# A change to a kernel

A Trainium2 kernel in raw Bass. Each change is traced through the code before it is run; then its result is given, and at the end why.

## The inputs

From the reference program:

~~~python
kernel_name = 'mk_vit_tower_cls_d1_tok_img256_r4_d1f86f'
~~~

The reference program's inputs, by name, type and shape:

~~~text
x: float32 [64, 64, 64, 1]
cls_tok: float32 [1, 1, 64]
L0_tok_p_w: float32 [3, 32]
L0_tok_p_b: float32 [32]
L0_tok_fw1: float32 [4, 32, 32, 12, 12, 2]
L0_tok_fw2: float32 [4, 32, 32, 12, 12, 2]
L0_tok_w_w: float32 [4, 32, 32]
L0_tok_w_b: float32 [4, 32]
L0_tok_bn_g: float32 [4, 32]
L0_tok_bn_b: float32 [4, 32]
L0_tok_q_w: float32 [32, 1]
L0_tok_q_b: float32 [1]
L0_attn_kln_weight: float32 [8, 1, 8]
L0_attn_kln_bias: float32 [8, 1, 8]
L0_attn_vln_weight: float32 [8, 1, 8]
L0_attn_vln_bias: float32 [8, 1, 8]
L0_ffn_router_w: float32 [8, 64]
L0_ffn_w1: float32 [8, 64, 64]
L0_ffn_b1: float32 [8, 64]
L0_ffn_w2: float32 [8, 64, 64]
L0_ffn_b2: float32 [8, 64]
~~~

## The kernel

This version passes the check below. Parts that the changes do not touch are left out, as marked.

~~~python
import numpy as np
import concourse.bass as bass
from concourse import mybir
from contextlib import ExitStack
BATCH, SIDE, CHANNELS, LAYERS = 64, 64, 32, 4
KX_HALF, KY = 12, 12
KX = 2 * KX_HALF
POSITIONS = SIDE * SIDE
QUAD = 4
QUADS = BATCH // QUAD
PAIRS = QUADS // 2
FEATURE_ROWS = 3
BN_EPS = 1e-5
HEADS, HEAD_DIM = 8, 8
DIM = HEADS * HEAD_DIM
EXPERTS = 8
TOKENS = SIDE + 1
LN_EPS = 1e-5
SLOTS = BATCH // 2 + 1
# ... lines 20 to 25 left out
    for half in range(2):
# ... lines 27 to 66 left out
def tower_kernel(nc, images, p_rows, p_cols, mode_w, conv_w, layer_cols, q_cols, cls_tok, head_rows,
# ... lines 68 to 74 left out
    half_d = nc.dram_tensor("half_inverse", [KY * 2, 4, 16, BATCH * CHANNELS], fp32, kind="Internal").ap()
    tok_d = nc.dram_tensor("token_maps", [BATCH, 8, 512], fp32, kind="Internal").ap()
    ctx = ExitStack()
    with ctx:
        def sem(name):
            return ctx.enter_context(nc.semaphore(name))
        def sems(name, n=2):
            return [sem(f"{name}{i}") for i in range(n)]
# ... lines 83 to 94 left out
        ps = ctx.enter_context(nc.psum_tensor("ps", [128, 8, 512], fp32))
        top = [0]
# ... lines 97 to 99 left out
        def view(at, n):
            if at + n <= 2 * POSITIONS:
                return inputs[:, at:at + n]
            if at + n <= AT_ARENA:
                return modes_region[:, at - 2 * POSITIONS:at - 2 * POSITIONS + n]
            return arena[:, at - AT_ARENA:at - AT_ARENA + n]
        at_in = take(2 * POSITIONS)
        at_modes = take(MODES)
        at_map = take(2 * POSITIONS)
# ... lines 109 to 111 left out
        at_img = take(POSITIONS)
        at_half = take(2 * 2048)
        vin = [view(at_in + s * POSITIONS, POSITIONS) for s in range(2)]
        vmap = [view(at_map + s * POSITIONS, POSITIONS) for s in range(2)]
# ... lines 116 to 155 left out
        estage = [view(take(128), 128) for _ in range(2)]
        mv = view(take(2), 2)
        tiny = view(take(8), 8)
        sc, sh = view(take(1), 1), view(take(1), 1)
# ... lines 160 to 166 stand in the diff
        layer_in = sem("layer_in")
        t_ready = sem("t_ready")
        t_prod = sem("t_prod")
        e_copied = sems("e_copied")
        f_in = sems("f_in")
        f_high, f_low = sem("f_high"), sem("f_low")
        t_split = sem("t_split")
        r_copied = sems("r_copied")
        g_high, g_low = sem("g_high"), sem("g_low")
        ld = [sems("ld_a"), sems("ld_b")]
        relu_done = sem("relu_done")
        transposed = sem("transposed")
        dft_full = sem("dft_full")
        part_a, part_v = sem("part_a"), sem("part_v")
        xs_full = sem("xs_full")
        modes_a, modes_v = sem("modes_a"), sem("modes_v")
        w_in = sems("w_in", 4)
        signed = sem("signed")
        mix_full = sems("mix_full")
        mix_ev = sems("mix_ev")
        mix_st = sems("mix_st")
        kx_in = sems("kx_in")
        ix_full = sems("ix_full")
        ix_ev = sems("ix_ev")
        ix_st = sems("ix_st")
        g_in = sems("g_in")
        out_full = sems("out_full")
        out_ev = sems("out_ev")
        stat_done = sems("stat_done")
        map_st = sems("map_st")
        bn_v, bn_p, bn_s = sem("bn_v"), sem("bn_p"), sem("bn_s")
        bn_ready = sem("bn_ready")
        vchain = sem("vchain")
        proj_full, proj_ev, proj_st = sems("proj_full"), sems("proj_ev"), sems("proj_st")
        passed = sem("passed")
        from_one = [dft_full, xs_full, modes_a, modes_v, *out_ev, *stat_done, *map_st, *proj_ev, *proj_st]
        def past(n):
            return n + 1
        at_tail = at_small - 4 * SLOTS - 3 * SLOTS * HEADS
        COLS = SLOTS * DIM
        MAPS = (BATCH // 2) * DIM
        TCOLS = SLOTS * 128
        tok = lambda n=COLS: view(take(n), n)
        as_slots = lambda t: t.rearrange("p (s d) -> p s d", d=DIM)
        as_heads = lambda t: t.rearrange("p (g d) -> p g d", d=HEAD_DIM)
        bf16 = mybir.dt.bfloat16
        top[0] = at_modes
        h0, n1, dev, sq, kk, vk, hsum = (tok() for _ in range(7))
        hrows = view(take(256), 256)
        router = view(take(EXPERTS), EXPERTS)
        w1 = view(take(512), 512)
        w2 = view(take(256), 256).rearrange("p (e d) -> p e d", d=DIM)
        b1 = view(take(4), 4)
        b2 = view(take(DIM), DIM)
        picks = view(take(512), 512)
# ... lines 222 to 228 stand in the diff
        assert top[0] <= at_tail
        h1, n2 = kk, vk
        outt = view(at_modes + 4 * COLS, 2048 + 128)
        top[0] = 0
# ... lines 233 to 235 left out
        n2r = take_r(TCOLS)
        w1h, w1l, rth, rtl = take_r(512), take_r(512), take_r(EXPERTS), take_r(EXPERTS)
        kvm = hid[1][:, 0:4096]
        kvc = view(take(DIM), DIM)
        clst = view(take(DIM), DIM)
        assert top[0] <= at_modes
        comb3 = h0[:, 1320:2112].rearrange("p (s e) -> p s e", e=24)
        s1, s2, s3, s4 = (view(at_tail + SLOTS * i, SLOTS) for i in range(4))
        g1, g2, g3 = (view(at_tail + 4 * SLOTS + SLOTS * HEADS * i, SLOTS * HEADS) for i in range(3))
        tok_in = sem("tok_in")
        ln_sum, ln_root = sem("ln_sum"), sem("ln_root")
        n1_ready, kv_ready = sem("n1_ready"), sem("kv_ready")
        n2_ready = sem("n2_ready")
        job_full = sems("job_full")
        job_ev = sems("job_ev")
        tok_st = sem("tok_st")
# ... lines 252 to 268 stand in the diff
        def wait_full(eng, k):
            eng.wait_ge(job_full[k % 2], k // 2 + 1)
        def wait_evacuated(eng, k):
            eng.wait_ge(job_ev[k % 2], k // 2 + 1)
        def sync_constants(sp):
            sp.dma_start(as_slots(h0)[:, BATCH // 2, :], cls_tok.broadcast_to([128, DIM])).then_inc(tok_in, 16)
            sp.dma_start(hrows.rearrange("p (a d) -> p a d", a=4),
                         head_rows.unsqueeze(0).broadcast_to([128, 4, DIM])).then_inc(tok_in, 16)
            for i in range(2):
                rows = slice(64 * i, 64 * i + 64)
                sp.dma_start(router[rows], router_t).then_inc(tok_in, 16)
                sp.dma_start(w1[rows].rearrange("p (e f) -> p e f", e=EXPERTS), w1_t).then_inc(tok_in, 16)
            sp.dma_start(w2, w2_rows).then_inc(tok_in, 16)
            sp.dma_start(b1, b1_cols).then_inc(tok_in, 16)
# ... lines 283 to 293 stand in the diff
            for i in range(2):
                sp.wait_ge(out_ready, i + 1)
                for e in range(2):
                    sp.dma_start(out[32 * i + e:32 * i + 32:2, 1:TOKENS, :].rearrange("s t d -> t s d"),
                                 o[64 * e:64 * e + 64, 16 * i:16 * i + 16, :]).then_inc(stored, 16)
            sp.wait_ge(out_ready, 3)
            sp.dma_start(out[:, 0, :], o[0:BATCH, BATCH // 2, :]).then_inc(stored, 16)
# ... lines 301 to 309 stand in the diff
                    .then_inc(ln_root, 1)
            else:
                nc.scalar.activation(g3[:, hd], g2[:, hd], ACT.Sqrt, bias=0.0, scale=1.0 / (HEAD_DIM - 1))\
                    .then_inc(ln_root, 1)
        def scalar_tokens(act):
            def evac(k, dst, rows, width):
                wait_full(act, k)
# ... lines 317 to 330 stand in the diff
            nc.scalar.activation(g2, g1, ACT.Exp).then_inc(exp_out, 1)
            def gelu(p):
                for i, (at, n) in enumerate(PARTS):
                    k = up_job(p, i)
                    wait_full(act, k)
                    src = ps[:, bank(k):bank(k) + 4, :].rearrange("p b n -> p (b n)")[:, 0:n]
                    nc.scalar.activation(hid[p][:, at:at + n], src, ACT.Gelu, bias=b1[:, p:p + 1])\
                        .then_inc(job_ev[k % 2], 1)
            for p in range(EXPERTS // 2 - 1):
                gelu(p)
            for i, (at, n) in enumerate(PARTS):
                evac(J_CT + i, combt[0:24, at:at + n], 24, n).then_inc(job_ev[(J_CT + i) % 2], 1)
            gelu(EXPERTS // 2 - 1)
            evac(J_OUT, outt[:, 0:2048], 128, 2048).then_inc(job_ev[J_OUT % 2], 1)
            evac(J_OUT + 1, outt[0:64, 2048:2176], 64, 128).then_inc(job_ev[(J_OUT + 1) % 2], 1)
        def tensor_tokens(pe):
            def begin(k):
                pe.wait_ge(job_ev[k % 2], k // 2)
            def cols(k, rows, width):
                return ps[rows, bank(k):bank(k) + 4, :].rearrange("p b n -> p (b n)")[:, 0:width]
            def turn(k, tiles, source, rows):
                begin(k)
                for i, t in enumerate(tiles):
                    last = nc.tensor.transpose(cols(k, rows, 2048)[:, 128 * i:128 * i + 128], source[:, t, :],
                                               ident)
                last.then_inc(job_full[k % 2], 1)
            groups = (range(0, 16), range(16, 32), range(32, 33))
            low, high = slice(0, 64), slice(64, 128)
# ... lines 359 to 368 stand in the diff
                             stop=True).then_inc(job_full[J_KVC % 2], 1)
            for e, k in ((0, J_KV), (1, J_KV2)):
                begin(k)
                rows = slice(64 * e, 64 * e + 64)
                for t in range(BATCH // 2):
                    last = nc.tensor.matmul(cols(k, low, 2048)[:, 64 * t:64 * t + 64], k3[rows, t, :],
                                            v3[rows, t, :], start=True, stop=True)
                last.then_inc(job_full[k % 2], 1)
            wait_evacuated(pe, J_KV)
            wait_evacuated(pe, J_KV2)
            for k, tiles in ((J_ATT, groups[0]), (J_ATT2, groups[1])):
                begin(k)
                for i, t in enumerate(tiles):
# ... lines 382 to 386 left out
                last.then_inc(job_full[k % 2], 1)
            begin(J_CLS)
            for b in range(BATCH):
# ... lines 390 to 392 left out
            last.then_inc(job_full[J_CLS % 2], 1)
            wait_evacuated(pe, J_CLS)
            begin(J_CLST)
# ... lines 396 to 402 stand in the diff
                        last = nc.tensor.matmul(cols(k, rows, 2048)[:, 128 * j:128 * j + 128], as_slots(n2)[:, t, :],
                                                ident, start=True, stop=True)
                last.then_inc(job_full[k % 2], 1)
# ... lines 406 to 408 left out
            begin(J_LOG)
            for t in range(SLOTS):
                for i, part in enumerate((rth, rtl)):
                    last = nc.tensor.matmul(cols(J_LOG, slice(0, 128), 264)[:, 8 * t:8 * t + 8],
                                            n2r[:, 128 * t:128 * t + 128], part, start=(i == 0), stop=(i == 1))
            last.then_inc(job_full[J_LOG % 2], 1)
            def up(p):
                for i, (at, n) in enumerate(PARTS):
                    k = up_job(p, i)
                    begin(k)
                    for j, part in enumerate((w1h, w1l)):
                        for c in range(0, n, 512):
                            w = min(512, n - c)
                            last = nc.tensor.matmul(ps[:, bank(k) + c // 512, 0:w], part[:, 128 * p:128 * p + 128],
                                                    n2r[:, at + c:at + c + w], start=(j == 0), stop=(j == 1))
                    last.then_inc(job_full[k % 2], 1)
            for p in range(EXPERTS // 2 - 1):
                up(p)
            pe.wait_ge(split_ready, 1)
            for i, tiles in enumerate(groups):
                turn(J_CT + i, tiles, comb3, slice(0, 24))
# ... lines 430 to 457 stand in the diff
                                           outt[:, 128 * c:128 * c + 128], ident)
            last.then_inc(job_full[(J_OUT + 2) % 2], 1)
            begin(J_OUT + 3)
            nc.tensor.transpose(cols(J_OUT + 3, slice(0, 128), 64), outt[0:64, 2048:2176], ident[0:64, 0:64])\
                .then_inc(job_full[(J_OUT + 3) % 2], 1)
        def vector_first_norms(dve, link, a, n, k):
            sl, hd = spans(a, n)
            at = slice(DIM * a, DIM * (a + n))
            x3, d3, q3 = (as_slots(t)[:, sl, :] for t in (h0, dev, sq))
            wide = lambda t: t[:, sl].unsqueeze(2).broadcast_to([128, n, DIM])
            link(nc.vector.reduce_sum(s1[:, sl], x3, AX.X))
            link(nc.vector.tensor_scalar(s4[:, sl], s1[:, sl], 1.0 / DIM, None, ALU.mult))
            link(nc.vector.tensor_tensor(d3, x3, wide(s4), ALU.subtract))
            link(nc.vector.tensor_tensor(sq[:, at], dev[:, at], dev[:, at], ALU.mult))
            nc.vector.reduce_sum(s2[:, sl], q3, AX.X).then_inc(ln_sum, 1)
            dve.wait_ge(ln_root, k)
            link(nc.vector.reciprocal(s4[:, sl], s3[:, sl]))
            link(nc.vector.tensor_tensor(as_slots(n1)[:, sl, :], d3, wide(s4), ALU.mult))
            nc.vector.tensor_tensor(hsum[:, at], h0[:, at], n1[:, at], ALU.add).then_inc(n1_ready, 1)
            n3, d3, q3 = (as_heads(t)[:, hd, :] for t in (n1, dev, sq))
            wide = lambda t: t[:, hd].unsqueeze(2).broadcast_to([128, n * HEADS, HEAD_DIM])
            link(nc.vector.reduce_sum(g1[:, hd], n3, AX.X))
            link(nc.vector.tensor_scalar(g2[:, hd], g1[:, hd], 1.0 / HEAD_DIM, None, ALU.mult))
            link(nc.vector.tensor_tensor(d3, n3, wide(g2), ALU.subtract))
            link(nc.vector.tensor_tensor(sq[:, at], dev[:, at], dev[:, at], ALU.mult))
            nc.vector.reduce_sum(g2[:, hd], q3, AX.X).then_inc(ln_sum, 1)
            dve.wait_ge(ln_root, k + 1)
            link(nc.vector.tensor_scalar(g1[:, hd], g3[:, hd], LN_EPS, None, ALU.add))
            link(nc.vector.reciprocal(g2[:, hd], g1[:, hd]))
            link(nc.vector.tensor_tensor(q3, d3, wide(g2), ALU.mult))
            row = lambda i: hrows[:, 64 * i:64 * i + 64].unsqueeze(1).broadcast_to([128, n, DIM])
            k3, v3, q3 = (as_slots(t)[:, sl, :] for t in (kk, vk, sq))
            link(nc.vector.tensor_tensor(k3, q3, row(0), ALU.mult))
            nc.vector.tensor_tensor(v3, q3, row(2), ALU.mult)
            link(nc.vector.tensor_tensor(k3, k3, row(1), ALU.add))
            last = nc.vector.tensor_tensor(v3, v3, row(3), ALU.add)
            if a == BATCH // 2:
                link(last)
                last = nc.vector.tensor_scalar(vk[:, MAPS:COLS], vk[:, MAPS:COLS], 1.0 / 64, None, ALU.mult)
            last.then_inc(kv_ready, 1)
        def vector_chain(dve, links):
            def link(ins):
                links[0] += 1
# ... lines 501 to 510 stand in the diff
            for whole, high, low in ((w1, w1h, w1l), (router, rth, rtl)):
                nc.vector.tensor_copy(high, whole).then_inc(parted, 1)
                dve.wait_ge(parted, 1 if whole is w1 else 3)
                nc.vector.tensor_tensor(low, whole, high.bitcast(fp32), ALU.subtract).then_inc(parted, 1)
            heads = lambda n: head_mask[0:64].unsqueeze(1).broadcast_to([64, n, DIM])
            wait_full(dve, J_KVC)
            link(nc.vector.tensor_tensor(kvc[0:64], ps[0:64, bank(J_KVC), 0:64], head_mask[0:64], ALU.mult))
            dve.sem_inc(job_ev[J_KVC % 2], 1)
            for k, at in ((J_KV, 0), (J_KV2, 2048)):
                wait_full(dve, k)
                src = ps[0:64, bank(k):bank(k) + 4, :].rearrange("p b (i d) -> p (b i) d", d=DIM)
                dst = kvm[0:64, at:at + 2048].rearrange("p (i d) -> p i d", d=DIM)
                link(nc.vector.tensor_tensor(dst, src, heads(32), ALU.mult))
                nc.vector.tensor_tensor(dst, dst, kvc[0:64].unsqueeze(1).broadcast_to([64, 32, DIM]), ALU.add)\
                    .then_inc(job_ev[k % 2], 1)
            def last_norm(i, a, n):
                x3, d3, q3 = (as_slots(t)[:, a:a + n, :] for t in (h1, dev, sq))
                at = slice(DIM * a, DIM * (a + n))
                wide = lambda t: t[:, a:a + n].unsqueeze(2).broadcast_to([128, n, DIM])
                link(nc.vector.reduce_sum(s1[:, a:a + n], x3, AX.X))
                link(nc.vector.tensor_scalar(s4[:, a:a + n], s1[:, a:a + n], 1.0 / DIM, None, ALU.mult))
# ... lines 532 to 538 stand in the diff
                wait_full(dve, k)
                nc.vector.tensor_tensor(h1[:, at:at + 1024], ps[:, bank(k):bank(k) + 2, :]
                                        .rearrange("p b n -> p (b n)"), hsum[:, at:at + 1024], ALU.add)\
                    .then_inc(job_ev[k % 2], 1)
                wait_evacuated(dve, k)
# ... lines 544 to 555 stand in the diff
                nc.vector.tensor_tensor(n2r[64:128, at:at + n], src, n2r[64:128, at:at + n].bitcast(fp32),
                                        ALU.subtract).then_inc(job_ev[k % 2], 1)
            wait_full(dve, J_LOG)
            e3 = lambda t: t.rearrange("p (s e) -> p s e", e=EXPERTS)
            wide = lambda t: t.unsqueeze(2).broadcast_to([128, SLOTS, EXPERTS])
            fall = falling.unsqueeze(1).broadcast_to([128, SLOTS, EXPERTS])
            logits = ps[:, bank(J_LOG), 0:SLOTS * EXPERTS]
            link(nc.vector.reduce_max(s1, e3(logits), AX.X))
            nc.vector.tensor_tensor(e3(g1), e3(logits), wide(s1), ALU.subtract).then_inc(job_ev[J_LOG % 2], 1)
# ... lines 565 to 570 left out
            first, other, key = e3(h0[:, 0:264]), e3(h0[:, 264:528]), e3(h0[:, 528:792])
            second, flag = e3(h0[:, 792:1056]), e3(h0[:, 1056:1320])
# ... lines 573 to 583 left out
            link(nc.vector.tensor_tensor(flag, first, second, ALU.add))
# ... lines 585 to 589 left out
            def three(value, rest, half, outs):
                link(nc.vector.tensor_copy(half, value))
                link(nc.vector.tensor_copy(outs[0], half))
                link(nc.vector.tensor_tensor(rest, value, half, ALU.subtract))
                link(nc.vector.tensor_copy(half, rest))
                link(nc.vector.tensor_copy(outs[1], half))
                link(nc.vector.tensor_tensor(rest, rest, half, ALU.subtract))
                link(nc.vector.tensor_copy(outs[2], rest))
            three(flag, key, e3(n1[:, 0:132].bitcast(bf16)), [comb3[:, :, 8 * i:8 * i + 8] for i in range(3)])
            three(b2[0:24], n1[0:24, 132:196], n1[0:24, 196:228].bitcast(bf16), [t[0:24] for t in b2p])
# ... lines 600 to 612 stand in the diff
                here = slice(1024 * i, 1024 * i + 1024)
                nc.vector.tensor_tensor(as_slots(dev[:, here]), turned[:, i], as_slots(hsum[:, here]), ALU.add)\
                    .then_inc(out_ready, 1)
            wait_full(dve, J_OUT + 3)
            nc.vector.tensor_tensor(dev[:, MAPS:COLS], ps[:, bank(J_OUT + 3), 0:64], hsum[:, MAPS:COLS], ALU.add)\
# ... lines 618 to 625 left out
        def half(tile, h):
            return tile[:, 2048 * h:2048 * h + 2048]
        def y_step(l, q):
            return 1 + QUADS * (l - 1) + q
        def x_step(l, q):
            return 1 + QUADS * l + q
        def input_use(p, it):
            return PAIRS * p + it
# ... lines 634 to 640 left out
        def _(sp):
            for s in from_one:
                sp.sem_inc(s, 1)
            for dst, src in ((img[0:BATCH, :], images), (fy.rearrange("p h n -> p (h n)"), fy_d), (fx, fx_d),
                             (ix[0:96, :], ix_d), (iy[0:96, :], iy_d), (masks, masks_d), (qcols, q_cols),
                             (pcol[0:32, :], p_cols), (p0, p_rows[0:1, :].broadcast_to([128, 32]))):
                sp.dma_start(dst, src).then_inc(tables_in, 16)
# ... lines 648 to 650 left out
            sp.dma_start(prow[BATCH:BATCH + FEATURE_ROWS, :], p_rows[1:4, :]).then_inc(grids_in, 16)
            def layer_tables(l):
                for j in range(QUAD):
                    src = conv_w[l] if isinstance(l, int) else \
                        conv_w[bass.ds(l, 1), :, :].rearrange("a c o -> (a c) o")
                    sp.dma_start(wbd[32 * j:32 * j + 32, 32 * j:32 * j + 32], src).then_inc(layer_in, 16)
                src = layer_cols[l] if isinstance(l, int) else \
                    layer_cols[bass.ds(l, 1), :, :].rearrange("a p n -> (a p) n")
                sp.dma_start(lcols, src).then_inc(layer_in, 16)
            def weights(l, ky):
                src = mode_w[l, ky] if isinstance(l, int) else \
# ... lines 662 to 664 left out
            def mix(l):
# ... lines 666 to 681 left out
                sp.wait_ge(dft_full, past(2 * y_step(l, QUADS)))
                apart(sp)
                weights(l, 3)
                for p in range(KY // 2):
# ... lines 686 to 688 left out
                    for m in range(2):
                        for ri in range(2):
                            k = ri * KX + m * KX_HALF
                            sp.dma_start(mixed_d[k:k + KX_HALF, p, :, :].rearrange("k o n -> o k n"),
                                         view(at_map + POSITIONS + p % 2 * 1536, 1536)
                                         [64 * m + 32 * ri:64 * m + 32 * ri + 32]
                                         .rearrange("o (k n) -> o k n", n=2 * BATCH)).then_inc(mix_st[p % 2], 16)
# ... lines 696 to 705 left out
            def g_load(q, s):
                for x in range(4):
                    src = half_d[:, x, :, bass.ds(q * 128, 128)]
                    sp.dma_start(gtile[s][24 * x:24 * x + 24], src).then_inc(g_in[s], 16)
            def input_load(l, q, s, h):
                sp.dma_start(half(vin[s], h), raw_half(l - 1, q, h)).then_inc(ld[s][h], 16)
            def output_pass(l, first):
# ... lines 713 to 723 left out
                def steps(it, more):
                    for s in range(2):
                        q = 2 * it + s
                        for h in range(2):
# ... lines 728 to 731 left out
                            elif more:
                                sp.wait_ge(out_full[h], QUADS * l + q + 1)
# ... lines 734 to 736 left out
                            else:
                                if h == 0:
                                    sp.wait_ge(map_st[s], past(32 * (PAIRS * l + 1)))
                                sp.wait_ge(out_full[h], QUADS * l + q + 1)
                                apart(sp)
                                input_load(l + 1, s, s, h)
                            sp.wait_ge(out_ev[h], past(QUADS * l + q + 1))
                            sp.dma_start(raw_half(l, q, h), half(vmap[s], h)).then_inc(map_st[s], 16)
# ... lines 745 to 747 left out
            def spectrum_pass(l):
                for ky in range(AHEAD - 1):
                    weights(l, ky)
                for s in range(2):
                    sp.wait_ge(map_st[s], past(32 * PAIRS * l))
# ... lines 753 to 758 left out
                for h in range(2):
                    sp.wait_ge(transposed, 2 * y_step(l, QUADS - 2) + h + 1)
                    apart(sp)
                    input_load(l, 0, 0, h)
                sp.wait_ge(transposed, 2 * y_step(l, QUADS - 1) + 2)
# ... lines 764 to 771 left out
            for ky in range(AHEAD - 1):
                weights(0, ky)
            mix(0)
            output_pass(0, True)
            with sp.Fori(1, LAYERS) as l:
                spectrum_pass(l)
                layer_tables(l)
                mix(l)
                output_pass(l, False)
            for s in range(2):
# ... lines 782 to 801 stand in the diff
            def part_evac(l, q, s, c, halves=(0, 1)):
                for h in halves:
                    act.wait_ge(dft_full, past(2 * c + h + 1))
                    if h == 0 and not isinstance(c, int):
                        act.wait_ge(xs_full, past(x_step(l, q) - 1))
                    for ri in range(2):
                        src = ps[0:64, 2 * h:2 * h + 2, 0:384].rearrange("p b (c n) -> p n b c", c=4)
                        last = nc.scalar.copy(
                            part[s][64 * ri:64 * ri + 64, :, 16 * h:16 * h + 16:2]
                            .rearrange("p k (b c) -> p k b c", c=4), src[:, 48 * ri:48 * ri + 48])
                    last.then_inc(part_a, 1)
            def modes_evac(q, s, c):
                act.wait_ge(xs_full, past(c + 1))
                for j in range(2):
                    for ri in range(2):
                        src = ps[32 * j:32 * j + 32, 4 + 2 * s:6 + 2 * s, 0:288]\
                            .rearrange("p h (y r x) -> p h y r x", y=6, r=2)[:, :, :, ri, :]
                        dst = modes[32 * ri:32 * ri + 32, :, :, bass.ds(QUAD * q + j, 1)]\
# ... lines 820 to 822 left out
            def relu(p, it, s, h):
                act.wait_ge(ld[s][h], 16 * (input_use(p, it) + 1))
# ... lines 825 to 843 left out
            def map_evac(l, it, s, h):
                act.wait_ge(out_full[h], QUADS * l + 2 * it + s + 1)
                if h == 0:
                    act.wait_ge(map_st[s], past(32 * (PAIRS * l + it)))
                    act.wait_ge(stat_done[s], past(PAIRS * l + it))
                nc.scalar.copy(half(vmap[s], h).rearrange("p (b n) -> p b n", b=4), ps[:, 4 * h:4 * h + 4, :])\
                    .then_inc(out_ev[h], 1)
            def norm_root(l):
                act.wait_ge(bn_p, 2 * l + 2)
                nc.scalar.activation(tiny[:, 3:4], ps[:, 1, 0:1], ACT.Sqrt, bias=eps_col).then_inc(bn_s, 1)
            act.wait_ge(zeroed, 5)
            part_evac(0, 0, 0, 0)
            act.wait_ge(xs_full, past(1))
# ... lines 857 to 888 left out
            with act.Fori(1, LAYERS) as l:
# ... lines 890 to 908 left out
                with act.Fori(0, PAIRS - 2) as it:
                    for s in range(2):
                        spectrum(l, it, s, True)
                for q in range(QUADS - 4, QUADS):
                    spectrum(l, q // 2, q % 2, q + 3 < QUADS)
# ... lines 914 to 922 left out
                            relu(2 * l - 1, it + n // 4, n % 4 // 2, n % 2)
                with act.Fori(0, PAIRS - 1) as it:
                    output(l, it, False)
# ... lines 926 to 946 stand in the diff
            def y_transform(l, q, s, c):
                pe.wait_ge(transposed, 2 * c + 2)
                blocks = vmap[s].rearrange("p (h d m) -> p h d m", h=2, d=16)
                for h in range(2):
# ... lines 951 to 958 left out
            def x_transform(l, q, s, c, x):
                pe.wait_ge(part_a, 2 * c + 2)
                pe.wait_ge(part_v, 2 * c + 2)
                if not isinstance(x, int):
                    pe.wait_ge(modes_a, past(x - 1))
                    pe.wait_ge(modes_v, past(x - 1))
# ... lines 965 to 969 left out
            def mix(l):
                pe.wait_ge(modes_a, past(x_step(l, QUADS)))
                pe.wait_ge(modes_v, past(x_step(l, QUADS)))
# ... lines 973 to 995 left out
            def map_out(l, it, s, stationary, source, ready):
                for h in range(2):
                    ready(h)
                    pe.wait_ge(out_ev[h], past(QUADS * l + 2 * it + s))
# ... lines 1000 to 1007 left out
                    if h == 0:
                        pe.wait_ge(g_in[s], 64 * (PAIRS * l + it + 1))
# ... lines 1010 to 1014 left out
            def norm_sums(l):
                for h in range(2):
                    pe.wait_ge(out_ev[h], past(QUADS * (l + 1)))
# ... lines 1018 to 1030 left out
            pe.wait_ge(modes_a, past(1))
            pe.wait_ge(modes_v, past(1))
            with pe.Fori(0, PAIRS) as it:
                for s in range(2):
                    pe.wait_ge(e_copied[s], it + 1)
                    pe.wait_ge(modes_a, past(2 * it + s))
                    pe.wait_ge(modes_v, past(2 * it + s))
# ... lines 1038 to 1042 left out
            def first_output(it, u):
                for s in range(2):
# ... lines 1045 to 1047 left out
                    for h in range(2):
                        pe.wait_ge(out_ev[h], past(q))
# ... lines 1050 to 1073 left out
            with pe.Fori(1, LAYERS) as l:
                pe.wait_ge(bn_ready, l)
                y_transform(l, 0, 0, y_step(l, 0))
                with pe.Fori(0, PAIRS - 1) as it:
# ... lines 1078 to 1081 left out
                y_transform(l, QUADS - 1, 1, y_step(l, QUADS - 1))
                for s in range(2):
                    x_transform(l, QUADS - 2 + s, s, y_step(l, QUADS - 2 + s), x_step(l, QUADS - 2 + s))
                pe.wait_ge(layer_in, 80 * (l + 1))
                mix(l)
                with pe.Fori(0, PAIRS) as it:
                    for s in range(2):
                        halves = 2 * (QUADS * (2 * l - 1) + 2 * it + s)
                        map_out(l, it, s, wbd, vin[s], lambda h: pe.wait_ge(relu_done, halves + h + 1))
                norm_sums(l)
# ... lines 1092 to 1107 stand in the diff
            links = [0]
            def link(ins):
                links[0] += 1
                ins.then_inc(vchain, 1)
                dve.wait_ge(vchain, links[0])
            def part_evac(l, q, s, c, halves=(0, 1)):
                for h in halves:
                    dve.wait_ge(dft_full, past(2 * c + h + 1))
                    if h == 0 and not isinstance(c, int):
                        dve.wait_ge(xs_full, past(x_step(l, q) - 1))
                    for ri in range(2):
                        src = ps[64:128, 2 * h:2 * h + 2, 0:384].rearrange("p b (c n) -> p n b c", c=4)
                        last = nc.vector.tensor_copy(
                            part[s][64 * ri:64 * ri + 64, :, 16 * h + 1:16 * h + 16:2]
                            .rearrange("p k (b c) -> p k b c", c=4), src[:, 48 * ri:48 * ri + 48])
                    last.then_inc(part_v, 1)
            def modes_evac(q, s, c):
                dve.wait_ge(xs_full, past(c + 1))
                for j in range(2, 4):
                    for ri in range(2):
                        src = ps[32 * j:32 * j + 32, 4 + 2 * s:6 + 2 * s, 0:288]\
# ... lines 1129 to 1137 left out
            def block_transpose(l, q, s, c, h):
                dve.wait_ge(relu_done, 2 * (QUADS * (2 * l - 2) + q) + h + 1)
                if h == 0:
                    dve.wait_ge(dft_full, past(2 * c - 2))
                xs = slice(32 * h, 32 * h + 32)
                nc.vector.transpose(y_rows(vmap[s])[:, xs], x_y(vin[s])[:, xs]).then_inc(transposed, 1)
# ... lines 1144 to 1161 left out
            def statistics(l, it, s):
                for h in range(2):
                    dve.wait_ge(out_ev[h], past(QUADS * l + 2 * it + s + 1))
# ... lines 1165 to 1170 left out
            def norm(l):
                for s in range(2):
                    dve.wait_ge(stat_done[s], past(PAIRS * (l + 1)))
# ... lines 1174 to 1204 left out
            nc.vector.transpose(y_rows(vmap[0]), x_y(img)).then_inc(transposed, 2)
# ... lines 1206 to 1214 left out
            dve.wait_ge(xs_full, past(1))
# ... lines 1216 to 1229 left out
            def expanded(it, more):
                for s in range(2):
                    dve.wait_ge(xs_full, past(x_step(0, 2 * it + s) + 1))
# ... lines 1233 to 1275 left out
            with dve.Fori(1, LAYERS) as l:
                for s in range(2):
                    dve.wait_ge(map_st[s], past(32 * PAIRS * l))
# ... lines 1279 to 1296 left out
            dve.wait_ge(bn_ready, LAYERS)
            link(nc.vector.tensor_tensor(tiny[:, 1:2], sc, qcols[:, 0:1], ALU.mult))
            link(nc.vector.tensor_scalar(proj, image_of, tiny[:, 1:2], None, ALU.mult))
            nc.vector.tensor_scalar(tiny[:, 7:8], qcols[:, 0:1], 1.0 / QUAD, None, ALU.mult).then_inc(bn_v, 1)
            dve.wait_ge(bn_p, 2 * LAYERS + 1)
# ... lines 1302 to 1342 left out
~~~

## The check

Each version is built for the chip and then run in the instruction-level simulator with its race detector on. The run must end, and the outputs must be finite and agree with the reference within bounds. A version can fail by a data race, a semaphore race, a deadlock, NaN or inf, wrong values, a read of memory that it has not written, or a refusal by the build. The simulator fills memory that was never written with NaN and refuses most reads of bytes that still belong to an earlier tile. The race detector takes semaphore waits and drains, with what follows from them, as order. Queue order serves between TensorE's matmuls and transposes, except in the row-tile case below; on another engine it does not order a compute instruction's write after an earlier compute instruction's read, whatever the distance. It also counts as data races, when nothing orders them, two engines on one PSUM bank and 32-partition quadrant, reads included; two matmuls from different row tiles of one tiling mode into one bank and quadrant; and two Pool instructions in which different Q7 cores both read or both write the same 16 partitions, the cores being counted from each operand's start partition. A wait on an engine's compute instruction covers its earlier compute instructions. Most reads of SBUF or PSUM bytes last written under another tensor's name are refused, padding included.

## Change 1, to the kernel above

~~~diff
--- before.py
+++ after.py
@@ -160,7 +160,7 @@
         proj = view(take(32), 32)
         qbias = view(take(1), 1)
         eps_col = view(take(1), 1)
-        hrow = [view(at_map + s * 1024, 1024) for s in range(2)]
+        hrow = [view(at_img + s * 1024, 1024) for s in range(2)]
         tables_in = sem("tables_in")
         zeroed = sem("zeroed")
         grids_in = sem("grids_in")
@@ -222,7 +222,7 @@
         pick = view(take(256), 256).bitcast(bf16)
         b2p = [view(take(DIM // 2), DIM // 2).bitcast(bf16) for _ in range(3)]
         assert top[0] <= at_map
-        top[0] = at_map + 2048
+        top[0] = at_map
         n1t = view(take(TCOLS), TCOLS)
         hid = [n1t] + [view(take(TCOLS), TCOLS) for _ in range(EXPERTS // 2 - 1)]
         combt = view(take(TCOLS // 2), TCOLS // 2).bitcast(bf16)
@@ -252,17 +252,21 @@
         n2_high = sem("n2_high")
         parted = sem("parted")
         exp_out = sem("exp_out")
+        spread_full, spread_ev = sem("spread_full"), sem("spread_ev")
         split_ready = sem("split_ready")
         out_ready = sem("out_ready")
         stored = sem("stored")
         (J_N1T, J_N1T2, J_N1C, J_KVC, J_KV, J_KV2, J_ATT, J_ATT2, J_CLS, J_CLST, J_N2T, J_N2T2, J_N2C, J_LOG,
          J_UP) = range(15)
         J_CT = J_UP + 9
-        J_BC = J_CT + 6
-        J_OUT = J_BC + 12
+        J_OUT = J_CT + 6
+        SPREAD = tuple((c, min(1024, TCOLS - c)) for c in range(0, TCOLS, 1024))
         def up_job(p, i):
             return J_UP + 3 * p + i + (3 if p == 3 else 0)
-        QUARTER = BATCH // 8
+        PROJECTED = [QUADS - 2, QUADS - 1, *range(QUADS - 2)]
+        GROUPS = ((14, 2), (0, 4), (4, 4), (8, 4), (12, 2))
+        ENDS = (2, 6, 10, 14, 16)
+        NORMED = ((BATCH // 2, 1), *((2 * a, 2 * n) for a, n in GROUPS))
         PARTS = ((0, 2048), (2048, 2048), (4096, 128))
         def bank(k):
             return 4 * (k % 2)
@@ -283,11 +287,12 @@
             sp.dma_start(picks[0:24], picks_d).then_inc(tok_in, 16)
             for i in range(3):
                 sp.dma_start(b2[8 * i:8 * i + 8], b2_rows).then_inc(tok_in, 16)
-        def quarter_load(sp, c):
+        def group_load(sp, c):
+            quad, n = GROUPS[c]
             for s in range(2):
-                sp.wait_ge(proj_st[s], past(64 * 2 * (c + 1)))
-            sp.dma_start(as_slots(h0)[:, QUARTER * c:QUARTER * c + QUARTER, :],
-                         tok_d[16 * c:16 * c + 16].rearrange("(s e) r (u y) -> (e r u) s y", e=2, y=DIM))\
+                sp.wait_ge(proj_st[s], past(64 * ENDS[c] // 2))
+            sp.dma_start(as_slots(h0)[:, 2 * quad:2 * (quad + n), :],
+                         tok_d[QUAD * quad:QUAD * (quad + n)].rearrange("(s e) r (u y) -> (e r u) s y", e=2, y=DIM))\
               .then_inc(tok_st, 16)
         def sync_tokens(sp):
             o = as_slots(dev)
@@ -301,9 +306,9 @@
             sp.wait_ge(stored, 80)
         def spans(a, n):
             return slice(a, a + n), slice(HEADS * a, HEADS * (a + n))
-        def first_roots(act, a, n, which):
-            step = 2 * (0 if a == BATCH // 2 else 1 + a // QUARTER) + which + 1
-            sl, hd = spans(a, n)
+        def first_root(act, i):
+            sl, hd = spans(*NORMED[i // 2])
+            which, step = i % 2, i + 1
             act.wait_ge(ln_sum, step)
             if which == 0:
                 nc.scalar.activation(s3[:, sl], s2[:, sl], ACT.Sqrt, bias=eps_col, scale=1.0 / DIM)\
@@ -317,14 +322,15 @@
                 src = ps[0:rows, bank(k):bank(k) + 4, :].rearrange("p b n -> p (b n)")[:, 0:width]
                 return nc.scalar.copy(dst, src)
             def last_root(i, a, n):
-                act.wait_ge(ln_sum, 11 + i)
+                act.wait_ge(ln_sum, 2 * len(NORMED) + 1 + i)
                 nc.scalar.activation(s3[:, a:a + n], s2[:, a:a + n], ACT.Sqrt, bias=eps_col, scale=1.0 / DIM)\
                     .then_inc(ln_root, 1)
             for k, (at, n) in zip((J_N1T, J_N1T2, J_N1C), PARTS):
                 evac(k, n1t[0:64, at:at + n], 64, n).then_inc(job_ev[k % 2], 1)
             last_root(0, 0, 16)
             evac(J_CLS, clst[0:64], 64, BATCH).then_inc(job_ev[J_CLS % 2], 1)
-            last_root(1, 16, 17)
+            last_root(1, 16, 16)
+            last_root(2, 32, 1)
             for k, (at, n) in zip((J_N2T, J_N2T2, J_N2C), PARTS):
                 evac(k, n2r[:, at:at + n], 128, n).then_inc(n2_high, 1)
             wait_evacuated(act, J_LOG)
@@ -359,10 +365,10 @@
             for s in range(2):
                 pe.wait_ge(proj_ev[s], past(PAIRS))
             pe.wait_ge(tok_in, 16 * 12)
-            pe.wait_ge(n1_ready, 5)
+            pe.wait_ge(n1_ready, len(NORMED))
             for k, tiles in zip((J_N1T, J_N1T2, J_N1C), groups):
                 turn(k, tiles, as_slots(n1), low)
-            pe.wait_ge(kv_ready, 5)
+            pe.wait_ge(kv_ready, len(NORMED))
             k3, v3 = as_slots(kk), as_slots(vk)
             begin(J_KVC)
             nc.tensor.matmul(cols(J_KVC, low, 64), k3[low, BATCH // 2, :], v3[low, BATCH // 2, :], start=True,
@@ -396,7 +402,7 @@
             nc.tensor.transpose(cols(J_CLST, low, 64), clst[0:64], ident[0:64, 0:64])\
                 .then_inc(job_full[J_CLST % 2], 1)
             for i, (k, tiles) in enumerate(zip((J_N2T, J_N2T2, J_N2C), groups)):
-                pe.wait_ge(n2_ready, min(i, 1) + 1)
+                pe.wait_ge(n2_ready, i + 1)
                 begin(k)
                 for j, t in enumerate(tiles):
                     for rows in (low, high):
@@ -430,28 +436,42 @@
             up(EXPERTS // 2 - 1)
             for i in range(3):
                 wait_evacuated(pe, J_CT + i)
+            def second_layer(k, step, c, width, parts, first, last_one):
+                weights, tokens = step
+                for i, (at, n) in enumerate(parts):
+                    last = nc.tensor.matmul(ps[64 * i:64 * i + 64, bank(k) + c, 0:width], weights,
+                                            tokens[:, at + width * c:at + width * c + width], start=first,
+                                            stop=last_one)
+                return last
+            biases = [(b2p[i][0:24, :], combt[0:24]) for i in range(3)]
+            experts = [(w2[:, p, :], hid[p]) for p in range(EXPERTS // 2)]
+            begin(J_OUT)
+            pe.wait_ge(job_ev[(J_OUT + 1) % 2], (J_OUT + 1) // 2)
             for p in range(EXPERTS // 2):
-                for i, (at, n) in enumerate(PARTS):
-                    k = J_BC + 3 * p + i
-                    begin(k)
+                for j, (at, n) in enumerate(SPREAD):
+                    step = len(SPREAD) * p + j
+                    if step >= 2:
+                        pe.wait_ge(spread_ev, step - 1)
                     for c in range(0, n, 512):
                         w = min(512, n - c)
-                        last = nc.tensor.matmul(ps[:, bank(k) + c // 512, 0:w], pick[0:24, 128 * p:128 * p + 128],
+                        last = nc.tensor.matmul(ps[:, bank(J_OUT + 1) + 2 * (step % 2) + c // 512, 0:w],
+                                                pick[0:24, 128 * p:128 * p + 128],
                                                 combt[0:24, at + c:at + c + w], start=True, stop=True)
-                    last.then_inc(job_full[k % 2], 1)
-            wait_evacuated(pe, J_BC + 11)
-            wait_evacuated(pe, J_BC + 10)
-            for k, width, parts in ((J_OUT, 512, PARTS[0:2]), (J_OUT + 1, 128, PARTS[2:3])):
-                begin(k)
-                steps = [(w2[:, p, :], hid[p][:]) for p in range(EXPERTS // 2)]
-                steps += [(b2p[i3][0:24, :], combt[0:24]) for i3 in range(3)]
-                for j, (weights, tokens) in enumerate(steps):
-                    for c in range(parts[0][1] // width):
-                        for i, (at, n) in enumerate(parts):
-                            last = nc.tensor.matmul(ps[64 * i:64 * i + 64, bank(k) + c, 0:width], weights,
-                                                    tokens[:, at + width * c:at + width * c + width],
-                                                    start=(j == 0), stop=(j == len(steps) - 1))
-                last.then_inc(job_full[k % 2], 1)
+                    last.then_inc(spread_full, 1)
+                    if j < 4:
+                        if p == 0:
+                            for i, step in enumerate(biases):
+                                second_layer(J_OUT, step, j, 512, PARTS[0:2], i == 0, False)
+                        else:
+                            pe.wait_ge(spread_ev, len(SPREAD) * p)
+                            second_layer(J_OUT, experts[p - 1], j, 512, PARTS[0:2], False, False)
+            pe.wait_ge(spread_ev, len(SPREAD) * (EXPERTS // 2))
+            for j in range(4):
+                last = second_layer(J_OUT, experts[-1], j, 512, PARTS[0:2], False, True)
+            last.then_inc(job_full[J_OUT % 2], 1)
+            for i, step in enumerate(biases + experts):
+                last = second_layer(J_OUT + 1, step, 0, 128, PARTS[2:3], i == 0, i == 6)
+            last.then_inc(job_full[(J_OUT + 1) % 2], 1)
             begin(J_OUT + 2)
             for c in range(16):
                 last = nc.tensor.transpose(cols(J_OUT + 2, slice(0, 128), 2048)[:, 128 * c:128 * c + 128],
@@ -501,10 +521,10 @@
                 ins.then_inc(vchain, 1)
                 dve.wait_ge(vchain, links[0])
             dve.wait_ge(tok_in, 16 * 12)
-            vector_first_norms(dve, link, BATCH // 2, 1, 1)
-            for c in range(4):
-                dve.wait_ge(tok_st, 16 * (c + 1))
-                vector_first_norms(dve, link, QUARTER * c, QUARTER, 3 + 2 * c)
+            for i, (a, n) in enumerate(NORMED):
+                if i:
+                    dve.wait_ge(tok_st, 16 * i)
+                vector_first_norms(dve, link, a, n, 2 * i + 1)
             for s in range(2):
                 dve.wait_ge(proj_full[s], PAIRS)
                 dve.wait_ge(proj_st[s], past(64 * PAIRS))
@@ -532,7 +552,7 @@
                 link(nc.vector.tensor_tensor(d3, x3, wide(s4), ALU.subtract))
                 link(nc.vector.tensor_tensor(sq[:, at], dev[:, at], dev[:, at], ALU.mult))
                 nc.vector.reduce_sum(s2[:, a:a + n], q3, AX.X).then_inc(ln_sum, 1)
-                dve.wait_ge(ln_root, 11 + i)
+                dve.wait_ge(ln_root, 2 * len(NORMED) + 1 + i)
                 link(nc.vector.reciprocal(s4[:, a:a + n], s3[:, a:a + n]))
                 nc.vector.tensor_tensor(as_slots(n2)[:, a:a + n, :], d3, wide(s4), ALU.mult).then_inc(n2_ready, 1)
             def attended(k, at):
@@ -544,12 +564,13 @@
             attended(J_ATT, 0)
             last_norm(0, 0, 16)
             attended(J_ATT2, 1024)
+            last_norm(1, 16, 16)
             link(nc.vector.tensor_copy(h1[:, MAPS:COLS], hsum[:, MAPS:COLS]))
             wait_full(dve, J_CLST)
             nc.vector.tensor_tensor(h1[0:BATCH, MAPS:COLS], hsum[0:BATCH, MAPS:COLS], ps[0:64, bank(J_CLST), 0:64],
                                     ALU.add).then_inc(job_ev[J_CLST % 2], 1)
             wait_evacuated(dve, J_CLST)
-            last_norm(1, 16, 17)
+            last_norm(2, 32, 1)
             for i, (k, (at, n)) in enumerate(zip((J_N2T, J_N2T2, J_N2C), PARTS)):
                 dve.wait_ge(n2_high, i + 1)
                 src = ps[64:128, bank(k):bank(k) + 4, :].rearrange("p b n -> p (b n)")[:, 0:n]
@@ -600,13 +621,14 @@
             nc.vector.tensor_copy(pick[0:24], picks[0:24]).then_inc(split_ready, 1)
             nc.vector.tensor_tensor(hsum, h1, n2, ALU.add).then_inc(n2_ready, 1)
             for p in range(EXPERTS // 2):
-                for i, (at, n) in enumerate(PARTS):
-                    k = J_BC + 3 * p + i
-                    wait_full(dve, k)
-                    src = ps[:, bank(k):bank(k) + 4, :].rearrange("p b n -> p (b n)")[:, 0:n]
+                for j, (at, n) in enumerate(SPREAD):
+                    step = len(SPREAD) * p + j
+                    dve.wait_ge(spread_full, step + 1)
+                    b = bank(J_OUT + 1) + 2 * (step % 2)
+                    src = ps[:, b:b + 2, :].rearrange("p b n -> p (b n)")[:, 0:n]
                     nc.vector.tensor_tensor(hid[p][:, at:at + n], hid[p][:, at:at + n], src, ALU.mult)\
-                        .then_inc(job_ev[k % 2], 1)
-            dve.wait_ge(n2_ready, 3)
+                        .then_inc(spread_ev, 1)
+            dve.wait_ge(n2_ready, 4)
             wait_full(dve, J_OUT + 2)
             turned = ps[:, bank(J_OUT + 2):bank(J_OUT + 2) + 4, :].rearrange("p b (t h d) -> p h (b t) d", h=2, d=DIM)
             for i in range(2):
@@ -782,20 +804,20 @@
                 sp.wait_ge(map_st[s], past(32 * PAIRS * LAYERS))
             sp.wait_ge(bn_ready, LAYERS)
             sync_constants(sp)
-            for q in range(QUADS):
-                s, it = q % 2, q // 2
-                if q + 2 < QUADS:
+            for k, q in enumerate(PROJECTED):
+                s, it = k % 2, k // 2
+                if 2 <= k < QUADS - 2:
                     sp.wait_ge(proj_full[s], it + 1)
                     for h in range(2):
-                        input_load(LAYERS, q + 2, s, h)
+                        input_load(LAYERS, k, s, h)
                 sp.wait_ge(proj_ev[s], past(it + 1))
                 for c in range(4):
                     dst = tok_d[QUAD * q:QUAD * q + QUAD, c:c + 5:4, :]
                     sp.dma_start(dst, hrow[s][32 * c:32 * c + QUAD].rearrange("j (r n) -> j r n", r=2))\
                       .then_inc(proj_st[s], 16)
-                if q % 4 == 0 and q:
-                    quarter_load(sp, q // 4 - 1)
-            quarter_load(sp, 3)
+                if k in ENDS:
+                    group_load(sp, ENDS.index(k))
+            group_load(sp, len(GROUPS) - 1)
             sync_tokens(sp)
         @block.scalar
         def _(act):
@@ -926,21 +948,19 @@
                 output(l, PAIRS - 1, True)
                 norm_root(l)
             act.wait_ge(bn_v, 3 * LAYERS + 2)
-            for s in range(2):
-                act.wait_ge(map_st[s], past(32 * PAIRS * LAYERS))
-            for q in range(QUADS):
-                s, it = q % 2, q // 2
+            roots = [0]
+            for k in range(QUADS):
+                s, it = k % 2, k // 2
                 act.wait_ge(proj_full[s], it + 1)
                 act.wait_ge(proj_st[s], past(64 * it))
                 nc.scalar.activation(hrow[s].rearrange("p (r n) -> p r n", r=2), ps[:, 2 * s:2 * s + 2, :],
                                      ACT.Identity, bias=qbias).then_inc(proj_ev[s], 1)
-                if q == 1:
-                    first_roots(act, BATCH // 2, 1, 0)
-                    first_roots(act, BATCH // 2, 1, 1)
-                if q >= 4 and q % 2:
-                    first_roots(act, QUARTER * (q // 4 - 1), QUARTER, q // 2 % 2)
-            for k in range(2):
-                first_roots(act, QUARTER * 3, QUARTER, k)
+                for _ in range(2 if k == 1 else k % 2 if k > 2 else 0):
+                    first_root(act, roots[0])
+                    roots[0] += 1
+            while roots[0] < 2 * len(NORMED):
+                first_root(act, roots[0])
+                roots[0] += 1
             scalar_tokens(act)
         @block.tensor
         def _(pe):
@@ -1092,16 +1112,22 @@
             pe.wait_ge(bn_v, 3 * LAYERS + 1)
             nc.tensor.matmul(ps[:, 7, 0:1], tiny[:, 6:7].broadcast_to([128, 128]), tiny[:, 7:8], start=True, stop=True)\
                 .then_inc(bn_p, 1)
-            with pe.Fori(0, PAIRS) as it:
+            def project(source, it, s, h):
+                if h == 0:
+                    pe.wait_ge(proj_ev[s], past(it))
+                for n in range(4):
+                    last = nc.tensor.matmul(ps[32 * n:32 * n + 32, 2 * s + h, :], proj,
+                                            half(source, h)[:, 512 * n:512 * n + 512], start=True, stop=True)
+                if h:
+                    last.then_inc(proj_full[s], 1)
+            for s in range(2):
+                for h in range(2):
+                    project(vmap[s], 0, s, h)
+            with pe.Fori(1, PAIRS) as it:
                 for s in range(2):
                     for h in range(2):
-                        pe.wait_ge(ld[s][h], 16 * (input_use(2 * LAYERS - 2, it) + 1))
-                        if h == 0:
-                            pe.wait_ge(proj_ev[s], past(it))
-                        for n in range(4):
-                            last = nc.tensor.matmul(ps[32 * n:32 * n + 32, 2 * s + h, :], proj,
-                                                    half(vin[s], h)[:, 512 * n:512 * n + 512], start=True, stop=True)
-                    last.then_inc(proj_full[s], 1)
+                        pe.wait_ge(ld[s][h], 16 * input_use(2 * LAYERS - 2, it))
+                        project(vin[s], it, s, h)
             tensor_tokens(pe)
         @block.vector
         def _(dve):
~~~

### Trace

1. Hunks in order.
 - `hrow` moves from `at_map` to `at_img`.
 - Token arena restarts at `at_map` instead of `at_map + 2048`.
 - Semaphores `spread_full`, `spread_ev` are added; J_BC jobs go, so J_OUT = J_CT + 6; tables PROJECTED, GROUPS, ENDS, NORMED.
 - `quarter_load` becomes `group_load`; `first_roots` becomes `first_root`.
 - The last norm splits in three (ln_sum, ln_root, n2_ready counts).
 - PE second layer is interleaved with the spread in the J_OUT and J_OUT+1 banks.
 - DVE loop over NORMED; DVE spread loop.
 - SP, ACT and PE projection loops start with quads 14 and 15 straight from `vmap`.

2. Job parity. J_UP = 14, J_CT = 23, J_OUT = 29 (odd, banks 4-7), J_OUT+1 = 30 (banks 0-3), J_OUT+2 = 31, J_OUT+3 = 32. Before, J_BC = 29 and J_OUT = 41, also odd. `up_job(3, i)` = 14+9+i+3 = 26..28, so J_CT = 23..25 and the last ups are 26, 27, 28. Each k up to 28 has one full and one evacuated increment. `begin(29)` waits job_ev[1] >= 14: odd jobs 1..27 are 14. The J_OUT+1 wait is job_ev[0] >= 15: even jobs 0..28 are 15. Both close, since job 28 is gelu evacuated by ACT, and all hid writes complete behind it.

3. Spread banks. step%2 selects banks 0-1 or 2-3 of J_OUT+1. SPREAD over TCOLS = 33*128 = 4224 is (0,1024)..(3072,1024),(4096,128): five steps per p, 20 in all. Step s waits spread_ev >= s-1, meaning steps 0..s-2 evacuated, which frees that bank pair. DVE waits spread_full >= step+1 and reads two banks; for n = 128 it slices one bank's first 128 columns, all written. Increments come from one engine each, in order. Bank of DVE read against PE writes: other pair or banks 4-7. This holds.

4. Is hid ready for DVE in the spread? DVE's spread_full wait covers PE after `begin(J_OUT)` and the J_OUT+1 wait, which took the gelu evacuations. Gelu(3) jobs 26..28 all lie behind those counts. PE reads combt after `wait_evacuated` J_CT. `pick` was written with split_ready awaited by PE earlier, and the `b2p` writes precede split_ready on DVE. Closed.

5. Accumulation in banks 4-7. For p = 0, j = 0..3: biases with start on i == 0, for rows 0-63 and 64-127, width 512, per bank. Two column tiles in different quadrants, as before. Then experts[p-1] for p = 1..3 and experts[3] with stop. Each bank holds one group of full width, so start clears only its own bank × quadrants. Spread matmuls use other banks. Row tiles: weights of 24 rows (K = 24) at partition 0 and 128-row matmuls mix; the pick matmul of K = 24 writes banks 0-3 while second_layer writes 4-7. Do the K = 24 biases and K = 128 experts count as different row tiles of one tiling mode? The former code accumulated w2 (K = 128) and b2p (K = 24) into one bank too, both at row start 0, so no differing row tile position arises. Closed on row position.

6. second_layer for p>=1 waits spread_ev >= 5p, all five of expert p-1 multiplied. At p=1, j=0: step 5 has been issued by PE with spread_ev >= 4; then it waits for 5, which DVE delivers from step 4, already issued. Step 5's data is not needed. No cycle. At the end spread_ev >= 20, then J_OUT+1 with start in bank 0, columns 0-127; bank 0's last spread reader is evacuated. Slicing: `tokens[:, at + width*c ...]` with PARTS[0:2] at 0 and 2048, c = j. PARTS[2:3]: i = 0, rows 0-63, at 4096. `i == 6` is the last of 3+4. combt[0:24] is bf16 and b2p is bf16; w2 and hid keep their former operand types. Name `step` is rebound by `for i, step in enumerate(biases)` at p = 0, but it is reassigned from len(SPREAD)*p + j at the next j. Uses of `step` after the rebind in one iteration: none, since the matmul bank and the wait come earlier. Closed.

7. job_full counts. J_OUT increments job_full[1] to 29//2+1 = 15: odd jobs 1..29 are 15. J_OUT+1: 16 even jobs 0..30. ACT evac of J_OUT then J_OUT+1; `begin(J_OUT+2)` waits job_ev[1] >= 15, so J_OUT is evacuated. `outt` reads of J_OUT+3 need job_ev[0] >= 16, J_OUT+1. Closed. outt lies at at_modes + 4*COLS, over kk/vk/hsum slots: 4*COLS starts kk (h0,n1,dev,sq,kk), 2176 columns reach just into vk by 64; unchanged.

8. Projection order. PROJECTED = [14,15,0..13]. k=0,1 read vmap[0], vmap[1] of quads 14, 15: output pass s = q%2 places those there. ACT's map evacuation into vmap ends with `out_ev`; DVE `norm` waited on stat_done, bn_ready and PE's bn_p chain follow. PE reads vmap after `bn_v >= 3*LAYERS+1`, which DVE issues after proj; DVE's stat_done covers out_ev of both halves of quad 15. But does the PE read vmap columns in the (h, n) layout of raw_half? The store writes `half(vmap[s], h)` to raw_half contiguously and the load reads it back to vin, so the same layout. Closed.

9. vin loads. Output pass's tail `else` branch loads `input_load(l + 1, s, s, h)`, quads 0 and 1, into vin during the last iteration, count 16*(input_use(2L-2,0)+1). Formerly used at it = 0 with quads 0, 1; now at it = 1: 16*input_use(2L-2, 1) = 16*(PAIRS*p + 1), the same number. Projection k = 2 and 3 is quads 0, 1. SP for 2 <= k < 14 waits proj_full[s] >= it+1 and loads quad k: at k = 2, quad 2 goes to vin[0], after projection it=1 read vin[0]. PE it = 2 takes quad 2 = PROJECTED[4]. Last load k = 13, quad 13, PE it = 7, s = 1, PROJECTED[15] = 13. Count at it = 7: six loads past the first, 16*input_use(...,7). Good.

10. group_load counts. ENDS = (2,6,10,14,16): after k = 2, group 0 (quads 14, 15) needs positions 0,1: proj_st >= past(64*1) each, four DMAs × 16. ENDS 6 → 3 per s → 192: k = 0..5 cover 14,15,0..3. ENDS 10: quads 4..7. 14: 8..11. 16: 12, 13. `ENDS.index(k)` at 2, 6, 10, 14 issues groups 0..3, then group 4. proj_st at each moment may exceed by the k = 2 DMA in flight on s = 0: sem value 64 could be met by mixed increments? The k = 2 store waits proj_ev[s] >= past(1), ACT's second, which itself waits proj_st >= past(64). So earlier ones are complete; likewise before k = 6 stores. DVE waits tok_st >= 16*i: five group loads may be in flight together? Group c+1 is issued after four more positions; no SP wait on tok_st is printed between. If group 0 and group 1 loads overlap, tok_st 16 could be met by a mix. The former quarter loads had the same form: each `tok_st` count shared, quarters four positions apart with no wait for completion printed. The spacing between groups 3 and 4 is now two positions. Does something order them? Group 4's wait is proj_st for positions 14, 15, whose ACT evacuation at k = 15 follows roots that wait ln_sum, which needs DVE to have taken tok_st of prior groups. That must be counted.

11. ACT roots: k = 1 → two (root 0, 1, of NORMED[0]); k = 3,5,...,15 one each: roots 2..8. Root 2 at k = 3 waits ln_sum 3, which is DVE's group 0, tok_st >= 16. Group 1 load is issued at SP k = 6, after proj_ev for k = 6, after root 2 at k = 3, so group 0 landed before group 1 issue. Group 1 → roots 4, 5 at k = 7, 9; group 2 issued at k = 10, after root 4. Group 2 → root 6 at k = 11; group 3 issued at k = 14 after root 6. Group 3 → root 8 at k = 15, placed after evacuation k = 15. Group 4 is issued after the k = 15 stores, needing proj_ev for k = 15, which precedes root 8. So the last ordering is root 7 at k = 13, still group 2 (roots 6, 7). Hence group 3 need not have landed when group 4 is issued.

12. Can tok_st >= 64 (i = 4, group 3) be met by group 4's increments? Group 3 issues at k = 14 after the k = 14 stores; its wait needs positions through 13 only. Group 4 waits proj_st >= past(64*8), so it needs the stores of positions 14 and 15 to land, but those are independent of group 3's load. Nothing ties group 3's completion. Both loads can be in flight on tok_st, and the Trainium skill's DMA page warns that two DMAs in flight on one semaphore let a partial mix meet the count. In the old code, quarter 2 issued at q = 12 and quarter 3 after q = 15: old roots at q = 5,7 quarter 0, 9,11 quarter 1, 13,15 quarter 2; root at q = 13 (quarter 2 first) preceded proj_ev of q = 14, which SP needed before quarter 3. So the old form was ordered, and the new last pair is not.

13. Other places: last norm: ln_sum 2*6+1+i = 13.., DVE ln_root the same, n2_ready 1..3 then hsum makes 4. Slots a = 28, n = 4 for the first group and 32 for the class fit spans. hrow over img, 2048 columns: img was last read in the first pass; the removed ACT map_st wait guarded hrow over vmap. The arena from `at_map` overlaps vmap: n1t is written after PE's n1_ready wait, with proj and map stores past. These close.

14. Weighing: the riskiest access is the group 3 wait on tok_st while group 4's load may be in flight. No wait among the printed lines orders group 3's increments before group 4's, so a semaphore race is the forecast. It depends on reachability, not timing, if the detector looks at order; the remaining hunks balance.

Verdict before the run: it fails with a semaphore race (chance of passing: 22 in 100).

### Result

The version failed with a semaphore race.

~~~text
SemaphoreRace: SP (I-1039) increments semaphore 180:tok_st from 64 to 80 and is not ordered after DVE (I-5646)'s wait for it >= 64, which can be met by SP (I-1031) (incremented it to 64) and also by this update: on hardware the wait may pass after either.
~~~

## Why change 1 failed

Another version passed the same check. Against the failing version:

~~~diff
--- before.py
+++ after.py
@@ -248,7 +248,7 @@
         n2_ready = sem("n2_ready")
         job_full = sems("job_full")
         job_ev = sems("job_ev")
-        tok_st = sem("tok_st")
+        tok_st = sems("tok_st", 5)
         n2_high = sem("n2_high")
         parted = sem("parted")
         exp_out = sem("exp_out")
@@ -293,7 +293,7 @@
                 sp.wait_ge(proj_st[s], past(64 * ENDS[c] // 2))
             sp.dma_start(as_slots(h0)[:, 2 * quad:2 * (quad + n), :],
                          tok_d[QUAD * quad:QUAD * (quad + n)].rearrange("(s e) r (u y) -> (e r u) s y", e=2, y=DIM))\
-              .then_inc(tok_st, 16)
+              .then_inc(tok_st[c], 16)
         def sync_tokens(sp):
             o = as_slots(dev)
             for i in range(2):
@@ -460,8 +460,8 @@
                     last.then_inc(spread_full, 1)
                     if j < 4:
                         if p == 0:
-                            for i, step in enumerate(biases):
-                                second_layer(J_OUT, step, j, 512, PARTS[0:2], i == 0, False)
+                            for i, bias in enumerate(biases):
+                                second_layer(J_OUT, bias, j, 512, PARTS[0:2], i == 0, False)
                         else:
                             pe.wait_ge(spread_ev, len(SPREAD) * p)
                             second_layer(J_OUT, experts[p - 1], j, 512, PARTS[0:2], False, False)
@@ -523,7 +523,7 @@
             dve.wait_ge(tok_in, 16 * 12)
             for i, (a, n) in enumerate(NORMED):
                 if i:
-                    dve.wait_ge(tok_st, 16 * i)
+                    dve.wait_ge(tok_st[i - 1], 16)
                 vector_first_norms(dve, link, a, n, 2 * i + 1)
             for s in range(2):
                 dve.wait_ge(proj_full[s], PAIRS)
~~~

The Trainium skill's page on DMA asks for one semaphore per in-flight slot, since a wait between two DMAs that share one can pass before the earlier has landed; the message reports such a wait, which either of two SP updates can meet. `group_load` gives all five loads `.then_inc(tok_st, 16)`. DVE takes group 3, `NORMED[4]`, at `dve.wait_ge(tok_st, 16 * i)` with i = 4, so 64.

SP issues group 3 after the stores of k = 14, and group 4 after those of k = 15. ACT's `first_root` at k = 13 is root 7, which still belongs to group 2. Root 8, the first to need group 3, follows the k = 15 evacuation. Group 4's stores need only that evacuation, so nothing makes group 3's load land first. I-1031 brings the count to 64; I-1039 takes it from 64 to 80 unordered with the wait.

In the passing kernel the last quarter was issued after q = 15. The root at q = 13 already needed quarter 2, and ACT's later evacuations, which SP awaited, followed it.

The repair's `sems("tok_st", 5)`, `.then_inc(tok_st[c], 16)` and `dve.wait_ge(tok_st[i - 1], 16)` give each load its own count, which is a cure. A chip is exposed too: that page reports stale data when a later DMA's early engine increments fill an earlier DMA's count. This kernel was not run on one.

The trace in hindsight. Steps 11 and 12 decided it, by placing root 8 after the k = 15 evacuation and finding no tie between groups 3 and 4. The message settles the doubt that step 10 left open.

Step 10 is false in "Group c+1 is issued after four more positions", "quarters four positions apart" and "now two positions". Groups 3 and 4 are issued at k = 14 and after k = 15, one position apart. The last two quarters were issued at q = 12 and after q = 15, three apart. Step 10's "past(1)" for the k = 2 store is false too: there it = 1, so `sp.wait_ge(proj_ev[s], past(it + 1))` waits for past(2), which is ACT's second evacuation as the step says.

Step 7's "over kk/vk/hsum slots" is false: 2176 columns cover `kk` and 64 of `vk`, not `hsum`.

Step 13's claim about the last read of `img` rests on left-out lines.

To carry over. When loads that share one counting semaphore are regrouped or reordered, check for each consecutive pair with a waited-for count between them, the last above all, that some wait makes the earlier load land before the later one is issued.
